# A change to a kernel

A Trainium2 kernel in Tile for eight cores. Each change is traced through the code before it is run; then its result is given, and at the end why.

## The inputs

From the reference program:

~~~python
kernel_name = 'mk_xattn_ffn_d1_seqx_r4_9c85bd'
~~~

The reference program's inputs, by name, type and shape, before any split over the cores:

~~~text
x: bfloat16 [8, 512, 256]
ctx_1024: bfloat16 [8, 512, 256]
L0_xattn_Wq: bfloat16 [256, 256]
L0_xattn_Wkv: bfloat16 [256, 512]
L0_xattn_Wo: bfloat16 [256, 256]
L0_xattn_rel_bias: bfloat16 [32, 16]
L0_ffn_gate_weight: bfloat16 [32, 256]
L0_ffn_e_score_correction_bias: bfloat16 [32]
L0_ffn_experts_gate_up: bfloat16 [32, 256, 256]
L0_ffn_experts_down: bfloat16 [32, 256, 128]
L0_ffn_shared_gate_w: bfloat16 [256, 256]
L0_ffn_shared_up_w: bfloat16 [256, 256]
L0_ffn_shared_down_w: bfloat16 [256, 256]
~~~

## The kernel

This version passes the check below.

~~~python
import numpy as np
import ml_dtypes
from contextlib import ExitStack
from concourse import bass, mybir
from concourse.libnrt import PhysicalAddress, get_dma_mask_from_physical, logical_to_physical_core_id
BF = mybir.dt.bfloat16
F16 = mybir.dt.float16
F32 = mybir.dt.float32
ALU = mybir.AluOpType
ACT = mybir.ActivationFunctionType
AX = mybir.AxisListType
ENG = mybir.EngineType
NH, D, E, NE = 16, 16, 256, 32
NPB = 3
NSP = 2
def input_shard_spec():
    ax = ("core_a", "core_b", "hbm")
    return {"x": (ax, None, None), "ctx_1024": (ax, None, None)}
def _bucket(rel):
    rel = np.asarray(rel)
    b = (rel > 0).astype(np.int64) * 16
    a = np.abs(rel)
    af = np.maximum(a, 1).astype(np.float32)
    large = 8 + (np.log(af / np.float32(8)).astype(np.float32) / np.float32(np.log(16.0)) * np.float32(8)).astype(np.int32)
    large = np.minimum(large, 15)
    return b + np.where(a < 8, a, large)
def _const_bucket():
    c = np.zeros((32, 512), np.float32)
    i = np.arange(511)
    c[_bucket(255 - i), i] = 1.0
    return c.astype(ml_dtypes.bfloat16)
def _const_flip():
    return np.eye(128, dtype=np.float32)[::-1].astype(ml_dtypes.bfloat16)
def _const_ident():
    return np.eye(128, dtype=np.float32).astype(np.float16)
def _const_mask():
    p = np.arange(128)
    return ((p[:, None] % 64) // 16 == np.arange(4)[None]).astype(np.float32)
def _const_sel():
    c = np.zeros((32, 8, 128), np.float32)
    for e in range(8):
        c[e, e] = 1.0
    return c.reshape(32, 1024).astype(ml_dtypes.bfloat16)
def kernel(tc, ins, outs):
    nc = tc.nc
    x_d, ctx_d, out_d = ins["x"], ins["ctx_1024"], outs[0]
    wq_d, wkv_d, wo_d, rb_d = ins["L0_xattn_Wq"], ins["L0_xattn_Wkv"], ins["L0_xattn_Wo"], ins["L0_xattn_rel_bias"]
    gate_d, gb_d = ins["L0_ffn_gate_weight"], ins["L0_ffn_e_score_correction_bias"]
    egu_d, ed_d = ins["L0_ffn_experts_gate_up"], ins["L0_ffn_experts_down"]
    sg_d, su_d, sd_d = ins["L0_ffn_shared_gate_w"], ins["L0_ffn_shared_up_w"], ins["L0_ffn_shared_down_w"]
    cb_d = nc.inline_tensor(_const_bucket(), name="c_bucket")
    cf_d = nc.inline_tensor(_const_flip(), name="c_flip")
    ci_d = nc.inline_tensor(_const_ident(), name="c_ident")
    cs_d = nc.inline_tensor(_const_sel(), name="c_sel")
    cm_d = nc.inline_tensor(_const_mask(), name="c_mask")
    with ExitStack() as st:
        cp = st.enter_context(tc.sbuf_pool(name="cp", bufs=1))
        dp = st.enter_context(tc.tile_pool(name="dp", bufs=1, space=bass.MemoryType.DRAM))
        wk = st.enter_context(tc.sbuf_pool(name="wk", bufs=3))
        psm = st.enter_context(tc.psum_pool(name="psm", bufs=1))
        pso = st.enter_context(tc.psum_pool(name="pso", bufs=2))
        pp = st.enter_context(tc.sbuf_pool(name="pp", bufs=8))
        hp = st.enter_context(tc.sbuf_pool(name="hp", bufs=4))
        zz = cp.tile([128, 512], BF, name="zz")
        nc.vector.memset(zz[:], 0.0)
        xt = cp.tile([128, 4, E], BF, name="xt")
        ctx = cp.tile([128, 4, E], BF, name="ctx")
        xv = x_d[:].rearrange("b (t p) h -> p (b t) h", p=128)
        cb = cp.tile([32, 512], BF, name="cb")
        rb = cp.tile([32, 16], BF, name="rb")
        flip = cp.tile([128, 128], BF, name="flip")
        ident = cp.tile([128, 128], F16, name="ident")
        msk = cp.tile([128, 4], F32, name="msk")
        wkv = cp.tile([128, 2, 512], BF, name="wkv")
        wq = cp.tile([128, 2, 256], BF, name="wq")
        wo = cp.tile([128, 2, 256], BF, name="wo")
        selE = cp.tile([128, 8, 128], BF, name="selE")
        cTs = [cp.tile([128, 256], BF, name=f"cT{h}") for h in range(2)]
        gbB = cp.tile([128, 32], BF, name="gbB")
        bfar = cp.tile([128, 2, 2, 4], BF, name="bfar")
        nc.vector.memset(bfar[:], 0.0)
        efar = cp.tile([128, 2, 16], BF, name="efar")
        onesF = cp.tile([128, 17, 32], BF, name="onesF")
        nc.gpsimd.memset(onesF[:], 0.0)
        va3 = cp.tile([128, 2, 2, 4, 32], F16, name="va3")
        nc.gpsimd.memset(va3[:], 0.0)
        nh = cp.tile([128, 2], F32, name="nh")
        nc.vector.memset(nh[:], -0.5)
        eps = cp.tile([128, 1], F32, name="eps")
        nc.vector.memset(eps[:], 1e-5)
        one1 = cp.tile([128, 128], BF, name="one1")
        nc.vector.memset(one1[:], 1.0)
        nc.vector.memset(selE[:], 0.0)
        for h in range(2):
            nc.vector.memset(cTs[h][:], 0.0)
        onesS = cp.tile([128, 2, 32], BF, name="onesS")
        va = cp.tile([128, 4, 2, 2, 4, 32], F16, name="va")
        for s in range(2):
            nc.vector.memset(onesS[:, s, 16 * s:16 * s + 16], 1.0)
            nc.vector.memset(onesS[:, s, 16 - 16 * s:32 - 16 * s], 0.0)
            nc.vector.memset(va[:, :, :, s, :, 16 - 16 * s:32 - 16 * s], 0.0)
        gT = cp.tile([128, 2, 32], BF, name="gT")
        sgT = cp.tile([128, 2, 256], BF, name="sgT")
        suT = cp.tile([128, 2, 256], BF, name="suT")
        sdT = cp.tile([128, 2, 256], BF, name="sdT")
        wgu = [cp.tile([128, 2, 1024], BF, name=f"wgu{i}") for i in range(8)]
        wd = [cp.tile([128, 1, 1024], BF, name=f"wd{i}") for i in range(8)]
        every = [cp.tile([128, 2, 8, E], BF, name=f"every{h}") for h in range(2)]
        ctxT = cp.tile([128, 2, 512], BF, name="ctxT")
        kr = [cp.tile([128, 512], F16, name=f"kr{c}") for c in range(2)]
        kT = [cp.tile([128, 4, 512], F16, name=f"kT{c}") for c in range(2)]
        qT = [cp.tile([128, 2, 256], F16, name=f"qT{h}") for h in range(2)]
        T = [cp.tile([128, 4, 384], BF, name=f"T{i}") for i in range(4)]
        ew = cp.tile([16, 512], BF, name="ew")
        attnT = [[cp.tile([128, 256], F16, name=f"attnT{h}{c}") for c in range(2)] for h in range(2)]
        xhT = [cp.tile([128, 2, 256], F16, name=f"xhT{h}") for h in range(2)]
        xlT = [cp.tile([128, 2, 256], F16, name=f"xlT{h}") for h in range(2)]
        cB = [cp.tile([128, 32, 256], BF, name=f"cB{h}") for h in range(2)]
        res = [cp.tile([128, 2, E], BF, name=f"res{h}") for h in range(2)]
        rcs = {(h, c): cp.tile([128, 256], F32, name=f"rc{h}{c}") for h in range(2) for c in range(2)}
        def stats(srcs, h):
            mv = wk.tile([128, 2, 2], F32, name="mv")
            s6s = []
            for i, s in enumerate(srcs):
                s6 = wk.tile([128, 6], F32, name="s6")
                nc.vector.bn_stats(s6[:], s)
                s6s.append(s6)
            for i in range(2):
                nc.vector.bn_aggr(mv[:, i, :], s6s[i][:])
            rs = wk.tile([128, 2], F32, name="rs")
            if h == 0:
                nc.scalar.activation(rs[:], mv[:, :, 1], ACT.Ln, bias=eps[:])
                nc.scalar.activation(rs[:], rs[:], ACT.Exp, scale=-0.5)
            else:
                va_ = wk.tile([128, 2], F32, name="va_")
                nc.vector.tensor_scalar(va_[:], mv[:, :, 1], 1e-5, None, ALU.add)
                nc.gpsimd.tensor_tensor(rs[:], va_[:], nh[:], ALU.pow)
            return mv, rs
        ms = tc.manual_schedule(engines={ENG.PE, ENG.Activation, ENG.DVE, ENG.Pool, ENG.SP})
        ms.__enter__()
        nc.sync.dma_start(out=xt[:, 0:2, :], in_=xv[:, 0:2, :])
        nc.scalar.dma_start(out=ctx[:], in_=ctx_d[:].rearrange("b (t p) h -> p (b t) h", p=128))
        nc.gpsimd.dma_start(out=rb[:], in_=rb_d[:])
        nc.sync.dma_start(out=flip[:], in_=cf_d[:])
        nc.scalar.dma_start(out=wkv[:], in_=wkv_d[:].rearrange("(c p) n -> p c n", p=128))
        nc.gpsimd.dma_start(out=cb[:], in_=cb_d[:])
        for side, row in ((0, 15), (1, 31)):
            nc.gpsimd.dma_start(out=efar[:, side, :], in_=rb_d[row:row + 1, :].broadcast_to([128, 16]))
        nc.scalar.preload_act_table_set("natural_log_exp_and_others")
        nc.sync.dma_start(out=ident[:], in_=ci_d[:])
        nc.sync.dma_start(out=wq[:], in_=wq_d[:].rearrange("(c p) n -> p c n", p=128))
        nc.sync.dma_start(out=msk[:], in_=cm_d[:])
        for side, row in ((0, 15), (1, 31)):
            nc.gpsimd.dma_start(out=bfar[0:128:64, side, :, :], in_=rb_d[row:row + 1, :].rearrange("o (c r a) -> (o r) c a", c=2, r=2))
        nc.sync.dma_start(out=xt[:, 2:4, :], in_=xv[:, 2:4, :])
        def mt(shape, dt):
            return psm.tile(shape, dt, name="mt")
        xns = {}
        def xstats(h):
            xs = [xt[:, 2 * h + i, :] for i in range(2)]
            xns[h] = (xs,) + stats(xs, h)
        def xnorm(h):
            xs, mv, rs = xns[h]
            xn = wk.tile([128, 2, E], F16, name="xn", bufs=2)
            for i in range(2):
                nc.vector.tensor_scalar(xn[:, i, :], xs[i], mv[:, i, 0:1], rs[:, i:i + 1], ALU.subtract, ALU.mult)
            xns[h] = xn
        def xtrans(h):
            xn = xns[h]
            xnT = wk.tile([128, 2, 256], F16, name="xnT", bufs=2)
            tp = mt([128, 2, 256], F16)
            for i in range(2):
                for c in range(2):
                    nc.tensor.transpose(tp[:, c, 128 * i:128 * i + 128], xn[:, i, 128 * c:128 * c + 128], ident[:])
            nc.vector.tensor_copy(xnT[:], tp[:])
            xns[h] = xnT
        def qproj(h, kp0=None):
            xnT = xns[h]
            qp = mt([128, 2, 256], F32)
            for c in range(2):
                for cc in range(2):
                    nc.tensor.matmul(qp[:, c, :], wq[:, cc, 128 * c:128 * c + 128], xnT[:, cc, :],
                                     start=(c == 0 and cc == 0), stop=(cc == 1), skip_group_check=True)
            for c in range(2):
                nc.vector.tensor_copy(qT[h][:, c], qp[:, c])
            if h == 0:
                for a in (0, 2):
                    nc.vector.tensor_scalar(kT[0][:, a, 256:512], kp0[:, 256:512], msk[:, a:a + 1], None, ALU.mult)
        def kproj(c, kp):
            for cc in range(2):
                nc.tensor.matmul(kp[:], wkv[:, cc, 128 * c:128 * c + 128], ctxT[:, cc, :], start=(cc == 0), stop=(cc == 1))
        def kmask(c, a):
            nc.gpsimd.tensor_tensor(kT[c][:, a, :], kr[c][:], msk[:, a:a + 1].broadcast_to([128, 512]), ALU.mult)
        def vproj(kb, vp):
            for c in range(2):
                nc.tensor.matmul(vp[:], ctxT[:, c, 128 * kb:128 * kb + 128], wkv[:, c, 256:512], start=(c == 0), stop=(c == 1))
            return vp
        def vevac(kb, vp):
            vv = vp[:].rearrange("p (c m s d) -> p c m s d", c=2, m=4, s=2)
            nc.vector.tensor_copy(va[:, kb, :, 0, :, 0:16], vv[:, :, :, 0, :])
            nc.vector.tensor_copy(va[:, kb, :, 1, :, 16:32], vv[:, :, :, 1, :])
        with tc.psum_pool(name="ps0", bufs=2) as ps0:
            jk = mt([128, 512], F32)
            def warm(n):
                for _ in range(n):
                    nc.tensor.matmul(jk[:], zz[:, 0:128], zz[:], start=True, stop=True, skip_group_check=True)
            warm(7)
            xstats(0)
            rbp = cp.tile([32, 2, 2, 2, 2], BF, name="rbp")
            for c in range(2):
                nc.vector.tensor_copy(rbp[:, c], rb[:, 8 * c:8 * c + 8].rearrange("b (r a s) -> b s a r", r=2, a=2))
            for c in range(2):
                tp = ps0.tile([128, 512], BF, name="tp")
                for t in range(4):
                    nc.tensor.transpose(tp[:, 128 * t:128 * t + 128], ctx[:, t, 128 * c:128 * c + 128], flip[:])
                nc.scalar.copy(ctxT[:, c, :], tp[:])
            xnorm(0)
            nc.scalar.activation(efar[:], efar[:], ACT.Exp)
            wps = ps0.tile([16, 512], F32, name="kp")
            kp0 = psm.tile([128, 512], F32, name="accA")
            xtrans(0)
            nc.tensor.matmul(wps[0:16, :], rbp[:].rearrange("b c s a r -> b (c s a r)"), cb[:], start=True, stop=True)
            nc.scalar.activation(ew[:], wps[0:16, :], ACT.Exp)
            for a in range(4):
                r = ew[a:a + 1, :]
                nc.sync.dma_start(out=T[0][:, a, :], in_=bass.AP(r.tensor, r.offset, [list(r.ap[0]), [1, 128], [1, 384]]))
            wscr = dp.tile([16, 512], BF, name="wscr")
            nc.sync.dma_start(out=wscr[:], in_=ew[:])
            nc.sync.dma_start(out=wo[:], in_=wo_d[:].rearrange("(c p) n -> p c n", p=128))
            nc.sync.dma_start(out=selE[0:32], in_=cs_d[:].rearrange("k (e p) -> k e p", e=8))
            nc.sync.dma_start(out=gbB[:], in_=gb_d[:].unsqueeze(0).broadcast_to([128, 32]))
            base = wscr[:]
            for i in range(1, 4):
                nc.sync.dma_start(out=T[i][:], in_=bass.AP(base.tensor, base.offset + 4 * i * 512, [[1, 128], [512, 4], [1, 384]]))
            nc.sync.dma_start_transpose(out=gT[:], in_=gate_d[:])
            nc.sync.dma_start_transpose(out=sgT[:], in_=sg_d[:])
            nc.sync.dma_start_transpose(out=suT[:], in_=su_d[:])
            nc.sync.dma_start_transpose(out=sdT[:], in_=sd_d[:])
            for i in range(8):
                nc.sync.dma_start_transpose(out=wgu[i][:], in_=egu_d[4 * i:4 * i + 4].rearrange("e i h -> (e i) h"))
                nc.sync.dma_start_transpose(out=wd[i][:], in_=ed_d[4 * i:4 * i + 4].rearrange("e h i -> (e h) i"))
            kproj(0, kp0)
            for a in (0, 2):
                nc.scalar.mul(kT[0][:, a, 0:256], kp0[:, 0:256], msk[:, a:a + 1])
            qproj(0, kp0)
            vps = [vproj(kb, pso.tile([128, 256], F32, name="os")) for kb in range(2)]
            nc.vector.tensor_copy(kr[0][:], kp0[:])
            for kb in range(2):
                vevac(kb, vps[kb])
            kmask(0, 1)
            kmask(0, 3)
        def efv(side, c, s):
            return efar[:, side, 8 * c + s:8 * c + 8:2].unsqueeze(2).broadcast_to([128, 4, 16])
        def prep():
            nc.gpsimd.tensor_copy(onesF[:, 0:16, 16:32], efar[:, 1, :].unsqueeze(2).broadcast_to([128, 16, 16]))
            yield
            kp = mt([128, 512], F32)
            kproj(1, kp)
            nc.vector.tensor_copy(kr[1][:], kp[:])
            yield
            kmask(1, 0)
            kmask(1, 2)
            yield
            vevac(2, vproj(2, mt([128, 256], F32)))
            yield
            vevac(3, vproj(3, mt([128, 256], F32)))
            yield
            for c in range(2):
                for s in range(2):
                    nc.gpsimd.tensor_tensor(va3[:, c, s, :, 16 * s:16 * s + 16], va[:, 3, c, s, :, 16 * s:16 * s + 16],
                                            efv(1, c, s), ALU.mult)
            yield
            xstats(1)
            yield
            yield
            for a in (1, 3):
                nc.vector.tensor_scalar(kT[1][:, a, :], kr[1][:], msk[:, a:a + 1], None, ALU.mult)
                yield
            xnorm(1)
            yield
            yield
            xtrans(1)
            yield
            yield
            qproj(1)
            yield
        acc = {}
        def chain(h):
            def pause(n0, n1):
                for _ in range((n0, n1)[h]):
                    yield
            yield from pause(5, 2)
            if h in acc:
                x2 = acc[h]
            elif h == 0:
                x2t = psm.tile([128, 2, 256], F32, name="accA")
                x2 = [x2t[:, i, :] for i in range(2)]
            else:
                x2 = [pso.tile([128, 256], F32, name="os")[:] for i in range(2)]
            acc[h] = x2
            for i in range(2):
                nc.tensor.matmul(x2[i], ident[:], xt[:, 2 * h + i, :], start=(i == 0 or h == 1), stop=False, skip_group_check=True)
                for c in range(2):
                    nc.tensor.matmul(x2[i], attnT[h][c][:, 128 * i:128 * i + 128], wo[:, c, :], start=False, stop=(c == 1),
                                     skip_group_check=True)
            yield from pause(3, 2)
            mv = wk.tile([128, 2, 2], F32, name="mv")
            s6 = [wk.tile([128, 6], F32, name="s6") for _ in range(2)]
            for i in range(2):
                nc.vector.bn_stats(s6[i][:], x2[i])
            yield
            for i in range(2):
                nc.vector.bn_aggr(mv[:, i, :], s6[i][:])
            yield
            va_ = wk.tile([128, 2], F32, name="va_")
            nc.vector.tensor_scalar(va_[:], mv[:, :, 1], 1e-5, None, ALU.add)
            rs = wk.tile([128, 2], F32, name="rs")
            nc.gpsimd.tensor_tensor(rs[:], va_[:], nh[:], ALU.pow)
            yield from pause(3, 3)
            xf, xh, xl = [], [], []
            for i in range(2):
                hi = wk.tile([128, E], F16, name="xh")
                nc.vector.tensor_scalar(hi[:], x2[i], mv[:, i, 0:1], rs[:, i:i + 1], ALU.subtract, ALU.mult)
                f = wk.tile([128, E], F32, name="xf")
                nc.vector.tensor_scalar(f[:], x2[i], mv[:, i, 0:1], rs[:, i:i + 1], ALU.subtract, ALU.mult)
                lo = wk.tile([128, E], F16, name="xl")
                nc.gpsimd.tensor_tensor(lo[:], f[:], hi[:], ALU.subtract)
                xf.append(f)
                xh.append(hi)
                xl.append(lo)
                yield
            yield from pause(4, 1)
            tp = mt([128, 2, 256], F16)
            for i in range(2):
                for c in range(2):
                    nc.tensor.transpose(tp[:, c, 128 * i:128 * i + 128], xh[i][:, 128 * c:128 * c + 128], ident[:])
            yield from pause(2, 1)
            nc.vector.tensor_copy(xhT[h][:], tp[:])
            yield from pause(3, 2)
            tp = mt([128, 2, 256], F16)
            for i in range(2):
                for c in range(2):
                    nc.tensor.transpose(tp[:, c, 128 * i:128 * i + 128], xl[i][:, 128 * c:128 * c + 128], ident[:])
            yield from pause(2, 1)
            nc.vector.tensor_copy(xlT[h][:], tp[:])
            yield from pause(3, 2)
            lp = mt([128, 2, 32], F32)
            k = 0
            for i in range(2):
                for src in (xhT[h], xlT[h]):
                    for c in range(2):
                        nc.tensor.matmul(lp[:, i, :], src[:, c, 128 * i:128 * i + 128], gT[:, c, :], start=(k == 0), stop=(k == 7),
                                         skip_group_check=True)
                        k += 1
            sc = wk.tile([128, 2, 33], F32, name="sc")
            nc.vector.memset(sc[:, :, 32:33], 1e-20)
            sg = sc[:, :, 0:32]
            if h == 0:
                nc.scalar.activation(sg, lp[:], ACT.Exp, scale=-1.0)
                yield from pause(4, 3)
                nc.vector.tensor_scalar(sg, sg, 1.0, None, ALU.add)
                yield
                nc.vector.reciprocal(sg, sg)
            else:
                nc.scalar.activation(sg, lp[:], ACT.Tanh, scale=0.5)
                yield from pause(4, 3)
                nc.vector.tensor_scalar(sg, sg, 0.5, 0.5, ALU.mult, ALU.add)
            yield
            sfc = wk.tile([128, 2, 32], F32, name="sfc")
            nc.vector.tensor_tensor(sfc[:], sg, gbB[:].unsqueeze(1).broadcast_to([128, 2, 32]), ALU.add)
            yield
            gm = wk.tile([128, 2, 8], F32, name="gm")
            nc.vector.tensor_reduce(gm[:], sfc[:].rearrange("p t (g e) -> p t g e", e=4), AX.X, ALU.max)
            yield
            m8 = wk.tile([128, 2, 8], F32, name="m8")
            gr = wk.tile([128, 2, 8], F32, name="gr")
            for t in range(2):
                nc.vector.max(m8[:, t, :], gm[:, t, :])
            yield
            nc.vector.memset(m8[:, :, 4:8], 3.0e38)
            yield
            for t in range(2):
                nc.vector.match_replace(gr[:, t, :], m8[:, t, :], gm[:, t, :], -3.0e38)
            yield
            nc.vector.tensor_tensor(gr[:], gr[:], gm[:], ALU.not_equal)
            yield
            mk = wk.tile([128, 2, 32], F32, name="mk")
            nc.vector.tensor_tensor(mk[:].rearrange("p t (g e) -> p (t g) e", e=4),
                                    sfc[:].rearrange("p t (g e) -> p (t g) e", e=4),
                                    gr[:].rearrange("p t g -> p (t g)").unsqueeze(2).broadcast_to([128, 16, 4]), ALU.mult)
            yield
            t8 = wk.tile([128, 2, 8], F32, name="t8")
            mr = wk.tile([128, 2, 32], F32, name="mr")
            for t in range(2):
                nc.vector.max(t8[:, t, :], mk[:, t, :])
            yield
            nc.vector.memset(t8[:, :, 6:8], 3.0e38)
            yield
            for t in range(2):
                nc.vector.match_replace(mr[:, t, :], t8[:, t, :], mk[:, t, :], -3.0e38)
            yield
            nc.vector.tensor_tensor(mr[:], mr[:], mk[:], ALU.not_equal)
            yield
            nc.vector.tensor_tensor(sg, sg, mr[:], ALU.mult)
            yield
            dn = wk.tile([128, 2], F32, name="dn")
            nc.vector.tensor_reduce(dn[:], sc[:], AX.X, ALU.add)
            yield
            nc.vector.reciprocal(dn[:], dn[:])
            yield
            cw = wk.tile([128, 2, 32], F16, name="cw")
            nc.vector.scalar_tensor_tensor(cw[:], sg, 2.5, dn[:].unsqueeze(2).broadcast_to([128, 2, 32]), ALU.mult, ALU.mult)
            yield
            yield
            cps = mt([32, 256], F16)
            for t in range(2):
                nc.tensor.transpose(cps[:, 128 * t:128 * t + 128], cw[:, t, :], ident[:])
            cT = cTs[h]
            yield
            nc.vector.tensor_copy(cT[0:32, :], cps[:])
            cd = dp.tile([32, 256], BF, name=f"cscr{h}")
            nc.sync.dma_start(out=cd[:], in_=cT[0:32, :])
            for lo, hi in ((0, 4), (4, 8), (8, 16), (16, 32)):
                nc.sync.dma_start(out=cB[h][:, lo:hi, :],
                                  in_=cd[lo:hi, :].rearrange("e t -> (e t)").unsqueeze(0).broadcast_to([128, 256 * (hi - lo)]))
            yield
        def step(g):
            if g is not None:
                next(g, None)
        pss_cm = tc.psum_pool(name="pss", bufs=2, reuse_waits="tile")
        pss = pss_cm.__enter__()
        pairs = [(h, c, s, kp) for h in range(2) for c in range(2) for s in range(2) for kp in range(2)]
        def scaled(pr):
            return pr > (0, 0, 0, 1)
        carry = []
        def scores(pr, gens, fine, tms, both=False):
            h, c, s, kp = pr
            Ps = []
            new = []
            for a_ in range(2):
                a = s + 2 * a_
                sps = pss.tile([128, 2, 2, 256], F32, name="sps")
                far = []
                for b in range(2):
                    kb = 2 * kp + b
                    for r in range(2):
                        nc.tensor.matmul(sps[:, r, b, :], kT[c][64 * r:64 * r + 64, a, 128 * kb:128 * kb + 128],
                                         qT[h][64 * r:64 * r + 64, c, :], start=(b == 0), stop=False,
                                         tile_position=(64 * r, 0), skip_group_check=True)
                    fq = [q for q in range(2) if abs(kb - (2 * h + q)) >= 2]
                    if len(fq) == 1 or fq and not scaled(pr):
                        far.append((b, 128 * fq[0], 128 * fq[-1] + 128))
                for b, lo, hi in far:
                    for r in range(2):
                        nc.tensor.matmul(sps[:, r, b, lo:hi], one1[64 * r:64 * r + 64, 0:128],
                                         bfar[64 * r:64 * r + 64, kp, c, a:a + 1].broadcast_to([64, hi - lo]),
                                         start=False, stop=False, tile_position=(64 * r, 0), skip_group_check=True)
                P = pp.tile([128, 2, 2, 256], BF, name="P")
                nc.scalar.activation(P[:], sps[:], ACT.Exp)
                new.append((pr, a_, P))
                if carry:
                    pv(*carry.pop(0))
                for g in gens + fine:
                    step(g)
                for tm in (tms[:2] if both and a_ == 0 else tms[a_:a_ + 1] if not both else []):
                    tmult(*tm)
                Ps.append(P)
                if a_ == 1 or pr[0] == 1 and pr[1] == 0:
                    finish_late()
                for g in fine + fine:
                    step(g)
            return Ps, new
        def tmult(pr, a_, P):
            h, c, s, kp = pr
            for b in range(2):
                kb = 2 * kp + b
                nq = [q for q in range(2) if abs(kb - (2 * h + q)) < 2]
                if nq:
                    lo, hi = 128 * nq[0], 128 * nq[-1] + 128
                    j = 256 * h + lo - 128 * (kb - 1)
                    (nc.vector if hi - lo == 256 or (h, c, s) == (0, 0, 0) or (h, c) == (1, 0) else nc.gpsimd).tensor_tensor(
                        P[:, :, b, lo:hi], P[:, :, b, lo:hi], T[2 * c + s][:, 2 * a_:2 * a_ + 2, j:j + hi - lo], ALU.mult)
        os_ = {}
        def pv(pr, Ps, whats=(0, 1)):
            h, c, s, kp = pr
            if (s, kp) == (0, 0) and 0 in whats:
                os_[h, c] = pso.tile([128, 2, 256], F32, name="os")
            o = os_[h, c]
            for what in whats:
                for b in range(2):
                    for m in range(4):
                        kb = 2 * kp + b
                        if what == 0:
                            w = va3[:, c, s, m, :] if (h, kb) == (0, 3) and scaled(pr) else va[:, kb, c, s, m, :]
                        elif kb == 3 - 3 * h and scaled(pr):
                            o0 = 32 * (8 * c + 2 * m + s) + 16 - 16 * s
                            w = onesF[:].rearrange("p k e -> p (k e)")[:, o0:o0 + 32]
                        else:
                            w = onesS[:, s, :]
                        nc.tensor.matmul(o[32 * m:32 * m + 32, what, :], w, Ps[m % 2][:, m // 2, b, :],
                                         start=(what == 0 and (s, kp, b) == (0, 0, 0)), stop=False,
                                         tile_position=(0, 32 * m), skip_group_check=True)
            if 1 in whats and (s, kp) == (1, 1) and (h, c) in ((0, 1), (1, 0)):
                rc = rcs[h, c]
                nc.scalar.activation(rc[:], o[:, 1, :], ACT.Ln)
                nc.scalar.activation(rc[:], rc[:], ACT.Exp, scale=-1.0)
                late.append((h, c))
        late = []
        def finish_late():
            while late:
                h, c = late.pop(0)
                nc.vector.tensor_tensor(attnT[h][c][:], os_[h, c][:, 0, :], rcs[h, c][:], ALU.mult)
        def norm(h, c):
            o = os_[h, c]
            rc = rcs[h, c]
            for k in range(4):
                nc.vector.reciprocal(rc[:, 64 * k:64 * k + 64], o[:, 1, 64 * k:64 * k + 64])
                yield
            nc.vector.tensor_tensor(attnT[h][c][:], o[:, 0, :], rc[:], ALU.mult)
            yield
        genP, genA, genB = prep(), chain(0), chain(1)
        q = []
        gens, fine = [genP], []
        tms = []
        for n, pr in enumerate(pairs):
            if n <= 8 and len(q) > 2:
                it = q.pop(0)
                carry += [it + ((0,),), it + ((1,),)]
            Ps, tms = scores(pr, gens, fine, tms, n == 8)
            q.append((pr, Ps))
            if n >= 8 and len(q) > 2:
                it = q.pop(0)
                pv(*it, whats=(0,) if n != 8 and n != 15 else (0, 1))
                if n != 8 and n != 15:
                    carry.append(it + ((1,),))
            if n == 8:
                pv(*q.pop(0))
                nc.gpsimd.tensor_copy(onesF[:, 0:16, 16:32], efar[:, 0, :].unsqueeze(2).broadcast_to([128, 16, 16]))
                for c in range(2):
                    for s in range(2):
                        v0 = va[:, 0, c, s, :, 16 * s:16 * s + 16]
                        nc.gpsimd.tensor_tensor(v0, v0, efv(0, c, s), ALU.mult)
                for g in gens + fine:
                    for _ in g:
                        pass
                gens, fine = [], [genA]
            if n == 6:
                gens = gens + [norm(0, 0)]
        for tm in tms:
            tmult(*tm)
        pss_cm.__exit__(None, None, None)
        psg = st.enter_context(tc.psum_pool(name="psg", bufs=2, reuse_waits="tile"))
        def gu(h, n, t0=0, nt=256):
            up = psg.tile([128, 2, nt], F32, name="up")
            gp = psg.tile([128, 2, nt], F32, name="gp")
            cb_ = None
            for which, dst in ((1, up), (0, gp)):
                if which == 0 and h == 0 and 2 <= n <= NPB:
                    cb_ = cbc(n)
                for j in range(2):
                    for c in range(2):
                        if n == 0:
                            w = (suT if which else sgT)[:, c, 128 * j:128 * j + 128]
                        else:
                            e = 2 * (n - 1) + j
                            w = wgu[e // 4][:, c, 256 * (e % 4) + 128 * which:256 * (e % 4) + 128 * which + 128]
                        nc.tensor.matmul(dst[:, j, :], w, xhT[h][:, c, t0:t0 + nt], start=(j == 0 and c == 0), stop=(c == 1),
                                         skip_group_check=True)
            return up, gp, cb_
        def cbc(n):
            cb_ = mt([128, 2, 256], F32)
            for j in range(2):
                nc.tensor.matmul(cb_[:, j, :], selE[:, 2 * (n - 1) + j, :], cTs[0][:], start=(j == 0), stop=True, skip_group_check=True)
            return cb_
        def gact(h, n, up, gp, cb_, slot=None, t0=0, nt=256):
            sg = hp.tile([128, 2, nt], BF, name="sg")
            if cb_ is not None:
                cs = hp.tile([128, 2, nt], BF, name="cs")
                nc.scalar.copy(cs[:], cb_[:])
            nc.scalar.activation(sg[:], gp[:], ACT.Silu)
            hh = hp.tile([128, 2, nt], BF, name="hh")
            if n == 0:
                nc.vector.tensor_tensor(hh[:], sg[:], up[:], ALU.mult)
            else:
                uc = hp.tile([128, 2, nt], BF, name="uc")
                cs = cs[:] if cb_ is not None else cB[h][:, 2 * (n - 1):2 * n, t0:t0 + nt]
                nc.vector.tensor_tensor(uc[:], up[:], cs, ALU.mult)
                step(slot)
                nc.vector.tensor_tensor(hh[:], sg[:], uc[:], ALU.mult)
            return hh
        def down(h, n, hh, ts=(0, 1)):
            ws = [sdT[:, j, :] if n == 0 else
                  wd[(2 * (n - 1) + j) // 4][:, 0, 256 * ((2 * (n - 1) + j) % 4):256 * ((2 * (n - 1) + j) % 4) + 256] for j in range(2)]
            jt = [(j, t) for j in range(2) for t in ts] if n < 16 else [(j, t) for t in ts for j in range(2)]
            for j, t in jt:
                nc.tensor.matmul(acc[h][t], hh[:, j, 128 * (t - ts[0]):128 * (t - ts[0]) + 128], ws[j],
                                 start=False, stop=(n == 16 and j == 1), skip_group_check=True)
            if n == 16:
                for t in ts:
                    if t == 0 or h == 1:
                        nc.scalar.copy(res[h][:, t, :], acc[h][t])
                    else:
                        nc.vector.tensor_copy(res[h][:, t, :], acc[h][t])
        def chainB():
            yield from norm(1, 1)
            yield from chain(1)
        oki = cp.tile([1, 1], mybir.dt.int32, name="oki")
        okf = cp.tile([128, 16], BF, name="okf")
        okr = cp.tile([128, 8, 16], BF, name="okr")
        nc.gpsimd.memset(okr[:], 0.0)
        def check():
            okc = wk.tile([128, 5], F32, name="okc")
            nc.gpsimd.memset(okc[:], 1.0)
            rbm = wk.tile([32, 16], F32, name="rbm")
            nc.gpsimd.tensor_scalar(rbm[:], rb[:], -6.0, 6.0, ALU.max, ALU.min)
            nc.vector.tensor_tensor(rbm[:], rbm[:], rb[:], ALU.is_equal)
            nc.vector.tensor_reduce(okc[0:32, 4:5], rbm[:], AX.X, ALU.min)
            cls = []
            for k in rcs:
                cl = pp.tile([128, 512], F32, name="P")[:, 0:256]
                nc.gpsimd.tensor_scalar(cl, rcs[k][:], 1e-30, 1e10, ALU.max, ALU.min)
                cls.append(cl)
            yield
            for k, cl in zip(rcs, cls):
                nc.vector.tensor_tensor(cl, cl, rcs[k][:], ALU.is_equal)
                yield
            for k, cl in enumerate(cls):
                nc.vector.tensor_reduce(okc[:, k:k + 1], cl, AX.X, ALU.min)
                yield
            okm = wk.tile([128, 1], F32, name="okm")
            nc.vector.tensor_reduce(okm[:], okc[:], AX.X, ALU.min)
            nc.vector.tensor_copy(okf[:], okm[:].broadcast_to([128, 16]))
            yield
        def count():
            cnt = mt([1, 8], F32)
            nc.tensor.matmul(cnt[:], one1[:, 0:1], okr[:, :, 0], start=True, stop=True)
            okn = wk.tile([1, 1], F32, name="okn")
            nc.vector.tensor_reduce(okn[:], cnt[:], AX.X, ALU.min)
            nc.vector.tensor_copy(oki[:], okn[:])
        def safe_attention():
            vevac(0, vproj(0, mt([128, 256], F32)))
            rp = mt([16, 512], F32)
            nc.tensor.matmul(rp[:], rb[:], cb[:], start=True, stop=True)
            wt = pp.tile([16, 1024], BF, name="P")
            nc.vector.tensor_copy(wt[:, 256:767], rp[:, 0:511])
            nc.vector.tensor_copy(wt[:, 0:256], wt[:, 256:257].broadcast_to([16, 256]))
            nc.vector.tensor_copy(wt[:, 767:1024], wt[:, 766:767].broadcast_to([16, 257]))
            ws2 = dp.tile([16, 1024], BF, name="ws2")
            nc.sync.dma_start(out=ws2[:], in_=wt[:])
            b2 = ws2[:]
            for hd in range(NH):
                c, r, a = hd // 8, hd % 8 // 4, hd % 4
                m, s = hd % 8 // 2, hd % 2
                Bt = T[hd % 4][:].rearrange("p a b -> p (a b)")
                nc.sync.dma_start(out=Bt[:, 0:896], in_=bass.AP(b2.tensor, b2.offset + 1024 * hd, [[1, 128], [1, 896]]))
                for qb in range(4):
                    h, q2 = qb // 2, qb % 2
                    sp = psg.tile([128, 512], F32, name="up")
                    nc.tensor.matmul(sp[:], qT[h][64 * r:64 * r + 64, c, 128 * q2:128 * q2 + 128], kT[c][64 * r:64 * r + 64, a, :],
                                     start=True, stop=True, tile_position=(64 * r, 0))
                    sb = pp.tile([128, 512], F32, name="P")
                    for kb in range(4):
                        u = 128 * (qb - kb + 3)
                        nc.vector.tensor_tensor(sb[:, 128 * kb:128 * kb + 128], sp[:, 128 * kb:128 * kb + 128], Bt[:, u:u + 128], ALU.add)
                    mx = wk.tile([128, 1], F32, name="mx")
                    nc.vector.tensor_reduce(mx[:], sb[:], AX.X, ALU.max)
                    nc.vector.tensor_scalar(mx[:], mx[:], -1.0, None, ALU.mult)
                    P = hp.tile([128, 512], F16, name="sg")
                    sm = wk.tile([128, 1], F32, name="sm")
                    nc.scalar.activation(P[:], sb[:], ACT.Exp, bias=mx[:], accum_out=sm[:])
                    nc.vector.reciprocal(sm[:], sm[:])
                    pt = psg.tile([128, 512], F16, name="gp")
                    for kb in range(4):
                        nc.tensor.transpose(pt[:, 128 * kb:128 * kb + 128], P[:, 128 * kb:128 * kb + 128], ident[:])
                    PT = hp.tile([128, 512], F16, name="uc")
                    nc.vector.tensor_copy(PT[:], pt[:])
                    o = mt([128, 16], F32)
                    for kb in range(4):
                        nc.tensor.matmul(o[:], PT[:, 128 * kb:128 * kb + 128], va[:, kb, c, s, m, 16 * s:16 * s + 16],
                                         start=(kb == 0), stop=(kb == 3))
                    nc.vector.tensor_scalar(kr[h][:, 256 * q2 + 16 * hd:256 * q2 + 16 * hd + 16], o[:], sm[:], None, ALU.mult)
            for qb in range(4):
                h, q2 = qb // 2, qb % 2
                for c in range(2):
                    tp = mt([128, 128], F16)
                    nc.tensor.transpose(tp[:], kr[h][:, 256 * q2 + 128 * c:256 * q2 + 128 * c + 128], ident[:])
                    nc.vector.tensor_copy(attnT[h][c][:, 128 * q2:128 * q2 + 128], tp[:])
        out_v = out_d[:].rearrange("r (t p) h -> p r t h", p=128)
        def collect(h):
            ev = every[h]
            sh = [ev[:]] + [okr[:]]
            with tc.collective(replica_groups=[list(range(8))], shared_outs=sh, sems=3) as cc:
                cc.remote_dma_broadcast_einops(okr[:], okf[:], remote_sem=cc.sems[2], repeat="R p f -> S p R f")
                for arm in tc.SwitchCoreId([ENG.Pool], n=512):
                    r = arm.logical % 8
                    if r != 0:
                        me = arm.pa.phys
                        dst = logical_to_physical_core_id(arm.logical - r, arm.node_id_4, trn_type="TRN2")
                        pa = PhysicalAddress.from_phys(dst)
                        mask = get_dma_mask_from_physical(me, dst)
                        m8_ = sum(1 << k for k in [k for k in range(16) if mask >> k & 1][:8])
                        for t in range(2):
                            cc.remote_dma(ev[:, t, r, :], res[h][:, t, :], remote_sem=cc.sems[t], pid=pa.pnc, routing_id=pa.rid,
                                          dma_engine_mask=m8_)
                    else:
                        cc.wait_entry_barrier(synchronizes=[ev[:]])
                        for t in range(2):
                            cc.wait_inc(cc.sems[t], 7 * 8, acquire=[ev[:, t]])
                cc.wait_inc(cc.sems[2], 16, acquire=[okr[:]])
            for t in range(2):
                nc.sync.dma_start(out=out_v[:, 1:8, 2 * h + t], in_=ev[:, t, 1:8, :])
                if t == 0:
                    nc.sync.dma_start(out=out_v[:, 0, 2 * h:2 * h + 2], in_=res[h][:])
        def redo():
            safe_attention()
            for h in range(2):
                for _ in chain(h):
                    pass
            for h in range(2):
                for n in range(17):
                    up, gp, cb_ = gu(h, n)
                    down(h, n, gact(h, n, up, gp, cbc(1) if (h, n) == (0, 1) else cb_))
                collect(h)
        genB = chainB()
        genC = check()
        prev = None
        for h in range(2):
            for n in range(17 if h == 0 else 17 - NSP):
                ug = ug1[:2] + (cbc(1),) if (h, n) == (0, 1) else gu(h, n)
                if (h, n) == (0, 0):
                    for i in q:
                        pv(*i)
                    ug1 = gu(0, 1)
                    for g in fine[::-1]:
                        for _ in g:
                            pass
                hh = gact(h, n, *ug, slot=genB if h == 0 else genC)
                if prev is not None:
                    down(*prev)
                if h == 0:
                    step(genB)
                    step(genB)
                else:
                    step(genC)
                if h == 0 and 8 <= n < 16:
                    k = n - 8
                    nc.gpsimd.memset(every[k // 4][:, (k % 4) // 2, 4 * (k % 2):4 * (k % 2) + 4], 0.0)
                prev = (h, n, hh)
                if (h, n) == (1, 11):
                    for _ in genC:
                        pass
                    collect(0)
                if (h, n) == (1, 14):
                    count()
            if h == 0:
                for _ in genB:
                    pass
        for t in range(2):
            for n in range(17 - NSP, 17):
                hh = gact(1, n, *gu(1, n, 128 * t, 128), t0=128 * t, nt=128)
                down(*prev)
                prev = (1, n, hh, (t,))
        down(*prev)
        collect(1)
        okv = nc.values_load(oki[0:1, 0:1], min_val=0, max_val=128, skip_runtime_bounds_check_because="a count of 128 partitions")
        with tc.If(okv < 128, preferred_fallthrough_block=False):
            redo()
        ms.__exit__(None, None, None)
~~~

## The check

Each version is built for the chip and then run in the instruction-level simulator with its race detector on. The run must end, and the outputs must be finite and agree with the reference within bounds. A version can fail by a data race, a semaphore race, a deadlock, NaN or inf, wrong values, a read of memory that it has not written, or a refusal by the build. The simulator fills memory that was never written with NaN and refuses most reads of bytes that still belong to an earlier tile. Tile gives a tile its slot at its first write; tiles of one tag take their slots in the order in which the code first writes them, while other ready work may be reordered; a deadlock over slots is found when the kernel is built. The race detector takes semaphore waits and drains, with what follows from them, as order. Queue order serves between TensorE's matmuls and transposes, except in the row-tile case below; on another engine it does not order a compute instruction's write after an earlier compute instruction's read, whatever the distance. It also counts as data races, when nothing orders them, two engines on one PSUM bank and 32-partition quadrant, reads included; two matmuls from different row tiles of one tiling mode into one bank and quadrant; and two Pool instructions in which different Q7 cores both read or both write the same 16 partitions, the cores being counted from each operand's start partition. A wait on an engine's compute instruction covers its earlier compute instructions. Most reads of SBUF or PSUM bytes last written under another tensor's name are refused, padding included.

## Change 1, to the kernel above

~~~diff
--- before.py
+++ after.py
@@ -165,22 +165,28 @@
             for i in range(2):
                 nc.vector.tensor_scalar(xn[:, i, :], xs[i], mv[:, i, 0:1], rs[:, i:i + 1], ALU.subtract, ALU.mult)
             xns[h] = xn
-        def xtrans(h):
+        def xtrans_pe(h):
             xn = xns[h]
-            xnT = wk.tile([128, 2, 256], F16, name="xnT", bufs=2)
             tp = mt([128, 2, 256], F16)
             for i in range(2):
                 for c in range(2):
                     nc.tensor.transpose(tp[:, c, 128 * i:128 * i + 128], xn[:, i, 128 * c:128 * c + 128], ident[:])
+            return tp
+        def xtrans(h):
+            xnT = wk.tile([128, 2, 256], F16, name="xnT", bufs=2)
+            tp = xtrans_pe(h)
             nc.vector.tensor_copy(xnT[:], tp[:])
             xns[h] = xnT
-        def qproj(h, kp0=None):
+        def qproj_pe(h):
             xnT = xns[h]
             qp = mt([128, 2, 256], F32)
             for c in range(2):
                 for cc in range(2):
                     nc.tensor.matmul(qp[:, c, :], wq[:, cc, 128 * c:128 * c + 128], xnT[:, cc, :],
                                      start=(c == 0 and cc == 0), stop=(cc == 1), skip_group_check=True)
+            return qp
+        def qproj(h, kp0):
+            qp = qproj_pe(h)
             for c in range(2):
                 nc.vector.tensor_copy(qT[h][:, c], qp[:, c])
             if h == 0:
@@ -279,10 +285,18 @@
             xnorm(1)
             yield
             yield
-            xtrans(1)
-            yield
-            yield
-            qproj(1)
+            xnT = wk.tile([128, 2, 256], F16, name="xnT", bufs=2)
+            tp = xtrans_pe(1)
+            yield
+            yield
+            nc.vector.tensor_copy(xnT[:], tp[:])
+            yield
+            xns[1] = xnT
+            qp = qproj_pe(1)
+            yield
+            yield
+            for c in range(2):
+                nc.vector.tensor_copy(qT[1][:, c], qp[:, c])
             yield
         acc = {}
         def chain(h):
@@ -523,12 +537,14 @@
         gens, fine = [genP], []
         tms = []
         for n, pr in enumerate(pairs):
-            if n <= 8 and len(q) > 2:
+            if n <= 7 and len(q) > 2 or n == 8:
                 it = q.pop(0)
                 carry += [it + ((0,),), it + ((1,),)]
             Ps, tms = scores(pr, gens, fine, tms, n == 8)
             q.append((pr, Ps))
-            if n >= 8 and len(q) > 2:
+            if n == 7:
+                pv(*q.pop(0))
+            if n > 8 and len(q) > 2:
                 it = q.pop(0)
                 pv(*it, whats=(0,) if n != 8 and n != 15 else (0, 1))
                 if n != 8 and n != 15:
~~~

### Trace

1. The diff, hunk by hunk.
 - Hunk 1 splits `xtrans` into `xtrans_pe` (an `mt` PSUM tile and four transposes) and the copy to `xnT`. It splits `qproj` into `qproj_pe` (an `mt` tile `qp` and four matmuls) and the copies to `qT[h]`. `kp0` loses its default.
 - Hunk 2 rewrites the tail of `prep()`: the transposes, the `xnT` copy, the projection matmuls and the `qT[1]` copies become separate segments with extra `yield` lines.
 - Hunk 3 alters the queue in the `pairs` loop: the conditions at `n <= 7` and `n == 8`, a new `pv(*q.pop(0))` at `n == 7`, and the later branch under `n > 8`. It touches `q`, `carry`, the `os` tag and the `P` tag (8 buffers).

2. Hunk 1, half 0. `xtrans(0)` now creates the `xnT` tile, then calls `xtrans_pe(0)`, then copies and sets `xns[0] = xnT`. The operands, order and shapes match the old body. `xnT` is first written by `nc.vector.tensor_copy(xnT[:], tp[:])`, as before. `qproj(0, kp0)` passes both arguments. The only call without `kp0` was `qproj(1)` in `prep()`, and hunk 2 removes it. This hunk closes for half 0.

3. Hunk 2, who writes what. `xns[1]` holds `xn` from `xnorm(1)` when `xtrans_pe(1)` reads it. `xns[1] = xnT` is set before `qproj_pe(1)` reads `xns[h]`. The names resolve, and each operand is the one used before. Could the single `mt` slot block? `tp` is written in one segment and read two segments later. In that span only pair work runs; `scores`, `tmult` and `pv` create no `mt` tile. The next `mt` writer is `qp`, after the copy of `tp`. No cycle over that slot appears.

4. Hunk 2, number of segments. Each call to `step(genP)` runs to the next `yield`. By hand:
 - 1: `onesF` copy. 2: `kproj(1, kp)` and `kr[1]`. 3: `kmask(1, 0)`, `kmask(1, 2)`. 4: `vevac(2, ...)`. 5: `vevac(3, ...)`. 6: `va3`. 7: `xstats(1)`. 8: empty.
 - 9 and 10: `kT[1]` for `a` 1 and 3. 11: `xnorm(1)`. 12: empty.
 - Before the change, 13 was `xtrans(1)`, 14 empty and 15 `qproj(1)`.
 - After the change, 13 is `xtrans_pe(1)`, 14 empty, 15 the `xnT` copy, 16 `qproj_pe(1)`, 17 empty, and 18 `nc.vector.tensor_copy(qT[1][:, c], qp[:, c])`.
The write of `qT[1]` moves from segment 15 to segment 18.

5. How many steps run before `qT[1]` is read? The loop starts with `gens, fine = [genP], []`. In `scores`, `for g in gens + fine: step(g)` runs once per `a_`, and `for g in fine + fine` runs over an empty list while `fine` is empty. `gens = gens + [norm(0, 0)]` at n = 6 adds another generator but no second `genP`. `genP` thus gets two steps per pair.
 - n = 0: segments 1 and 2. n = 4: segments 9 and 10. n = 6: segments 13 and 14. n = 7: segments 15 and 16.
 - n = 8: segment 17 in `a_ = 0` and segment 18 in `a_ = 1`.
The full drain, `for g in gens + fine: for _ in g: pass`, stands under `if n == 8` after `scores` has returned, so it does not help earlier.

6. The reader. `pairs` runs h outermost, eight pairs per h, so `pairs[8]` is (1, 0, 0, 0). In its `scores`, the first work after `sps` is created is `nc.tensor.matmul(sps[:, r, b, :], kT[c]..., qT[h][64 * r:64 * r + 64, c, :], ...)` with h = 1 and c = 0. These four matmuls of `a_ = 0` stand before that iteration's `step(g)`, which is segment 17 and does nothing. The four matmuls of `a_ = 1` also stand before their `step(g)`, which is segment 18. All eight matmuls that read `qT[1][:, 0]` therefore precede its first write in the code.

7. Could an earlier line have written `qT[1]`? It is created by `qT = [cp.tile([128, 2, 256], F16, name=f"qT{h}") for h in range(2)]` and has no memset, unlike `cTs` or `bfar`. The only other writer, the copy in `qproj`, is now called with h = 0 alone. Could reordering rescue it? Dependencies follow the order in which the accesses are traced, so the later copy counts as a write after these reads, not as their producer. `tc.manual_schedule` names all five engines, which also speaks for program order. The read is of a tile with no writer so far and, since a slot comes with the first write, no slot yet. The suspicion is confirmed on every schedule.

8. Hunk 3, queue by hand. After n = 2, q = [0, 1, 2]. n = 3 pops 0, and so on; n = 7 pops 4 into `carry`, giving [5, 6, 7] after the append. The new `pv(*q.pop(0))` consumes 5, leaving [6, 7]. At n = 8 the `or n == 8` arm pops 6 into `carry`; the append gives [7, 8]. The `n > 8` branch is skipped, and `pv(*q.pop(0))` under `n == 8` takes 7. q = [8], the same as before the change, when 5 went to `carry`, then 6 and 7 went directly.

9. Are the `P` tiles ready for those earlier `pv` calls? `tmult` of pair 5 is emitted during n = 6, before the new `pv` at the end of n = 7. `tmult` of pair 6 is emitted during n = 7, before the carry at n = 8. Pair 7's two are emitted together at n = 8, `a_ = 0`, through `both`, before its `pv`. With 8 `P` buffers, n = 8 reuses pair 4's slots, whose carry entries were both consumed in n = 7. The order of accumulation into `os_[0, 1]` stays 4, 5, 6, 7, so the `start` flag still falls on the first matmul. Hunk 3 closes.

10. Weighing. The first half and the queue change hold. The staged tail of `prep()` needs 18 steps and only 16 exist before the h = 1 scores, so the score matmuls of pair 8 read `qT[1]` before any instruction writes it. The read itself is the first fault, ahead of any NaN through `Exp` or wrong value later. A refusal at build over the missing slot is a lesser possibility, in the same place. The forecast is a read of memory that was never written.

Verdict before the run: it reads memory that it has not written, or goes out of bounds (chance of passing: 3 in 100).

### Result

The version read memory that it had not written, or went out of bounds.

~~~text
concourse.bass_interp.WorkerFailure: Worker process crashed during simulation: 1 (exit code 1), 2 (exit code 1), 3 (exit code 1), 4 (exit code 1), 5 (exit code 1), 6 (exit code 1), 7 (exit code 1), 8 (exit code 1)
Worker 1 raised RuntimeError: Attempt to read data for sbuf tensor qT1_182 (id: 58) accessed memory that's uninitialized
(The other workers' errors are in this exception's `raised`, and on stderr.)
~~~

## Trying a fix

Steps 4 to 7 already found this fault. The message's `qT1_182` is `qT[1]`: its only writer, the copy in segment 18, follows the scores of pair 8, while 16 steps of `genP` precede them. All eight workers exited; worker 1 names the read. A repair must save two segments. The two older empty ones, 8 and 12, spare the change's staging.

~~~diff
--- before.py
+++ after.py
@@ -279,10 +279,8 @@
             xstats(1)
             yield
-            yield
             for a in (1, 3):
                 nc.vector.tensor_scalar(kT[1][:, a, :], kr[1][:], msk[:, a:a + 1], None, ALU.mult)
                 yield
             xnorm(1)
-            yield
             yield
             xnT = wk.tile([128, 2, 256], F16, name="xnT", bufs=2)
~~~

The tail becomes `xnorm(1)` in 10, `xtrans_pe(1)` in 11, the `xnT` copy in 13, `qproj_pe(1)` in 14 and the `qT[1]` copies in 16. Segment 16 runs at n = 7, `a_ = 1`, before pair 8 reads them. There is no spare step. The `kT[1]` masks move one segment earlier, still after `kr[1]` and before pair 6. The `mt` slot keeps its order, and the queue change consumes pairs 5, 6 and 7 in order, so a hidden second fault is unlikely. Chance of passing: 92 in 100.

The patched version passed the check.

The run confirms that saving two segments lets the `qT[1]` copies come before pair 8's scores; the patched version was not run on a chip. The patch cures the fault and keeps the staging, but gives up two older pauses, after `xstats(1)` and `xnorm(1)`. "A repair must save two segments" is too strong: by the code, draining `genP` before pair 8 would also do. The queue hunk passed only together with the rest.

## Why change 1 failed

The deciding rule is that Tile derives dependencies from the traced order, so a copy traced later cannot be the producer of an earlier read. Before the change, segment 15 held `qproj(1)` and ran in the first step of pair 7, one step inside the 16. By the code, a chip would take pair 8's scores from bytes the projection had not written, so its first-pass attention for that pair would be wrong too (not run). `redo()` would recompute it, from a `qT[1]` written by then, only if the counts behind `okv` caught the damage.

The trace in hindsight. Steps 4 to 7 decided it and hold on recount. Step 10 left a refusal by the build as a lesser possibility. The result settles that: the program was built, and the simulator stopped on the read. Step 8's recount of `q` (`[8]` left in both orders) and step 9's slot reasoning also hold, and the patched version keeps the queue change unaltered. Step 3's point about the single `mt` slot is borne out by the patched version, which keeps the staged split. No step rested on left-out lines.

To carry over. When a change adds `yield` lines to a generator that a loop steps a fixed number of times, recount the segment of each producer against the steps taken before its first reader. A drain after that reader does not help.
